# A change to a kernel

A Trainium2 kernel in raw Bass. Each change is traced through the code before it is run; then its result is given, and at the end why.

## The inputs

From the reference program:

~~~python
kernel_name = 'mk_conv_seq_d2_conv_nchw384_r2_936206'
~~~

The reference program's inputs, by name, type and shape:

~~~text
x: float32 [32, 192, 32, 32]
L0_conv_qkv_w: float32 [192, 576]
L0_conv_qkv_b: float32 [576]
L0_conv_proj_w: float32 [192, 192]
L0_conv_proj_b: float32 [192]
L0_conv_rel_bias: float32 [225, 12]
L0_conv_norm1_g: float32 [192]
L0_conv_norm1_b: float32 [192]
L0_conv_norm2_g: float32 [192]
L0_conv_norm2_b: float32 [192]
L0_conv_fc1_w: float32 [192, 768]
L0_conv_fc1_b: float32 [768]
L0_conv_fc2_w: float32 [768, 192]
L0_conv_fc2_b: float32 [192]
L1_conv_gamma1: float32 [192]
L1_conv_beta1: float32 [192]
L1_conv_w_qkv: float32 [192, 576]
L1_conv_b_qkv: float32 [576]
L1_conv_w_proj: float32 [192, 192]
L1_conv_b_proj: float32 [192]
L1_conv_gamma2: float32 [192]
L1_conv_beta2: float32 [192]
L1_conv_w_fc1: float32 [192, 768]
L1_conv_b_fc1: float32 [768]
L1_conv_w_fc2: float32 [768, 192]
L1_conv_b_fc2: float32 [192]
~~~

## The kernel

This version passes the check below. Parts that the changes do not touch are left out, as marked.

~~~python
from contextlib import ExitStack
import concourse.bass as bass
from concourse import mybir
F32 = mybir.dt.float32
F16 = mybir.dt.float16
BF16 = mybir.dt.bfloat16
ALU = mybir.AluOpType
ACT = mybir.ActivationFunctionType
AX = mybir.AxisListType
IMAGES, C, SIDE = 32, 192, 32
HEADS, HD = 12, 16
PAIRS = HEADS // 2
WS, SHIFT = 8, 4
WIN = WS * WS
TOK = 2 * WIN
TILES = SIDE * SIDE // TOK
LAYERS = 2
STEPS = LAYERS * TILES
GROUP = 4
PHASES = STEPS // GROUP
HID = 4 * C
HC = HID // 128
CB = 64
WSCALE = 64.0
UNSCALE = 1.0 / WSCALE
QSCALE = HD ** -0.5
VW = HD + 1
CREDIT = 4
FIRST, LAST = 4, 4 + STEPS
EPS = 1e-5
KINDS = 4
REGIONS = 4
def visit(n):
    layer, group = ((1, 1), (0, 1), (1, 0), (0, 0))[n // GROUP % PHASES]
    return layer, group * GROUP + n % GROUP
def visit_in_layer(n):
    layer, _ = visit(n)
    return (n + (0 if layer else GROUP)) // (2 * GROUP) * GROUP + n % GROUP
def mlp_phase(s):
    return (s - FIRST) // GROUP - 1, (s - FIRST) % GROUP
def window_pieces(t):
    i, jp = t // 2, t % 2
    rows = [(0, WS, WS * i + SHIFT)] if i < 3 else [(0, SHIFT, SIDE - SHIFT), (SHIFT, SHIFT, 0)]
    cols = [(0, 2, 0, WS, SHIFT)] if jp == 0 else [
        (0, 1, 0, WS, 2 * WS + SHIFT), (1, 1, 0, SHIFT, SIDE - SHIFT), (1, 1, SHIFT, SHIFT, 0)]
    return [(w0, nw, r0, nr, c0, nc, row, col) for r0, nr, row in rows for w0, nw, c0, nc, col in cols]
def box_pairs(t, tile_view, image_view):
    tv = tile_view.rearrange("p k (w r c) -> p k w r c", w=2, r=WS)
    iv = image_view.rearrange("p k (r c) -> p k r c", r=SIDE)
    out = []
    for w0, nw, r0, nr, c0, nc, row, col in window_pieces(t):
        if nw == 2:
            for k in range(2):
                out.append((tv[:, k, :, r0:r0 + nr, :],
                            iv[:, k, row:row + nr, col:col + 2 * WS].rearrange("p r (w c) -> p w r c", w=2)))
        else:
            out.append((tv[:, :, w0, r0:r0 + nr, c0:c0 + nc], iv[:, :, row:row + nr, col:col + nc]))
    return out
def swin_program(nc, x, layers, rel_bias, ident_in, q_mask_in, k_mask_in, out):
    H2 = C // 2
    with ExitStack() as ctx:
        def sb(name, shape, dt):
            return ctx.enter_context(nc.sbuf_tensor(name, shape, dt))
        def sem(name):
            return ctx.enter_context(nc.semaphore(name))
        banks = [ctx.enter_context(nc.psum_tensor(f"bank{i}", [128, 512], F32)) for i in range(4)]
        ps_s = ctx.enter_context(nc.psum_tensor("ps_s", [128, 2, 512], F32))
        ps_t = ctx.enter_context(nc.psum_tensor("ps_t", [128, 2, 512], F32))
        ps_tr, ps_o, ps_qk, ps_v = banks
# ... lines 70 to 73 left out
        ident16 = sb("ident16", [128, 128], F16)
        pair_ident = sb("pair_ident", [128, 128], F16)
        neg_ident = sb("neg_ident", [128, 128], BF16)
        ones_row = sb("ones_row", [1, 128], F32)
        q_mask = sb("q_mask", [128, REGIONS], F32)
        k_mask = sb("k_mask", [128, KINDS + 1, REGIONS], F32)
        rel = sb("rel", [128, WIN, HEADS], F32)
# ... lines 81 to 87 left out
        rowsum = sb("rowsum", [1, 2 * C], F32)
        w_qkv = [sb(f"w_qkv{l}", [128, 4, 3 * C], F16) for l in range(LAYERS)]
        w_proj = [sb(f"w_proj{l}", [128, 4, C], F16) for l in range(LAYERS)]
        w_fc1 = [sb(f"w_fc1{l}", [128, 4, HID], F16) for l in range(LAYERS)]
        w_fc2 = [sb(f"w_fc2{l}", [128, 2, HC, C], F16) for l in range(LAYERS)]
        row16 = sb("row16", [1, 2 * C], F16)
        b_proj = [sb(f"b_proj{l}", [128, C], F32) for l in range(LAYERS)]
        b_fc1 = [sb(f"b_fc1{l}", [128, HC], F32) for l in range(LAYERS)]
        b_fc2 = [sb(f"b_fc2{l}", [128, C], F32) for l in range(LAYERS)]
        x_img = sb("x_img", [H2, 2, SIDE * SIDE], F32)
        x_win = sb("x_win", [H2, 2, SIDE * SIDE], F32)
        y_img = sb("y_img", [H2, 2, SIDE * SIDE], F32)
        x_new = sb("x_new", [128, GROUP, C], F32)
        x_mid = sb("x_mid", [128, GROUP, C], F32)
        x_tok = sb("x_tok", [128, TILES, C], F32)
        bn6 = sb("bn6", [128, 2, 2, 6], F32)
        mv = sb("mv", [128, 2, 2, 2], F32)
        nmean = sb("nmean", [128, 2, 2], F32)
        vare = sb("vare", [128, 2, 2], F32)
# ... lines 107 to 124 left out
        ot = sb("ot", [128, 2, 3, TOK], F16)
# ... lines 126 to 130 left out
        folded = sem("folded")
        made = sem("made")
        dve_chain = sem("dve_chain")
        tables = sem("tables")
        pool_chain = sem("pool_chain")
        COUNT = {name: STEPS for name in (
            "bn1a bn1 ln1a ln1b ln1 bias1 hi1 lo1 tr1 xt_done qk_mm v_mm mask_set qk_hi qk_lo v_hi v_lo tqk q_evac "
            "k_evac s_mm max_done shift exp_done tp p_hi p_lo pv o_evac inv_done o_norm o_hi o_lo to ot_done "
            "pr resid1 bn2a bn2 ln2a ln2b ln2 bias2 hi2 lo2 tr2 ht_done fc2 resid2").split()}
        AHEAD = dict.fromkeys(COUNT, GROUP)
        COUNT |= {name: PHASES * HC for name in ("fc1", "gelu", "h_hi", "h_lo")}
        AHEAD |= {name: HC for name in ("fc1", "gelu", "h_hi", "h_lo")}
# ... lines 143 to 145 left out
        S = {name: sem(name) for name in COUNT}
# ... lines 147 to 149 left out
        def when(eng, it, name, n):
            eng.wait_ge(S[name], it * COUNT[name] + (n + 1 + AHEAD[name] + CREDIT))
        def stream(n, which):
            layer, t = visit(n)
            return x_tok[:, t, :] if layer else (x_new, x_mid)[which][:, t % GROUP, :]
        def run(eng, slot):
            for s in range(-2 * GROUP, FIRST):
                slot(0, s, lambda n: n >= -GROUP)
            with eng.Fori(0, IMAGES) as it:
                for s in range(FIRST, LAST):
                    slot(it, s, lambda n: True)
            for s in range(LAST, STEPS + GROUP + 8):
                slot(IMAGES - 1, s, lambda n: n < STEPS + GROUP)
        def v_places(n, par, w, part):
            src = ps_v[w * WIN:(w + 1) * WIN, 0:C].rearrange("p (g a d) -> p g a d", a=2, d=HD)[:, :, par]
            return src, v_blk[par * 64:par * 64 + 64, n % 2, part, :, par, w, 0:HD]
        block = ctx.enter_context(nc.Block())
        A, B = slice(CB, C), slice(0, CB)
# ... lines 168 to 171 left out
            def twice(v, a, n):
                return bass.AP(tensor=v.tensor, offset=v.offset + a, ap=[[0, 2], [n, CB], [1, n]])
            def column(v, a):
                return v[a:a + 128].rearrange("(c a) -> c a", a=1)
# ... lines 176 to 212 left out
            def next_image(it):
                sp.wait_ge(x_ordered, 2 * it + 2)
                following = (it + 1) % IMAGES
                sp.dma_start(x_img[:, :, :], x[following if isinstance(it, int) else sp.snap(following)]
                             .rearrange("(k p) h w -> p k (h w)", k=2)).then_inc(x_loaded, 16)
            def store(image):
                sp.dma_start(out[image].rearrange("(k p) h w -> p k (h w)", k=2), y_img[:, :, :])\
                    .then_inc(y_stored, 16)
# ... lines 221 to 229 left out
        W_DMAS = [7, 2, 3, 1]
        @block.tensor
        def _(pe):
# ... lines 233 to 236 left out
            for l in range(LAYERS):
                sA1, sB1 = cols[:, l, 1, 0:1], cols[0:CB, l, 1, 1:2]
                sA2, sB2 = cols[:, l, 3, 0:1], cols[0:CB, l, 3, 1:2]
                pe.wait_ge(norm_in[l], 16 * 8)
                pe.wait_ge(w_in[4 * l], 16 * W_DMAS[0])
                pe.wait_ge(made, 1 + 4 * l)
                mm(ps_qk[0:1, 0:2 * C], sA1, stage[:, 0, 0, 0:2 * C], start=True, stop=False)
                mm(ps_qk[0:1, 0:2 * C], sB1, stage[0:CB, 0, 1, 0:2 * C], start=False, stop=True)
                for j, cs in enumerate((slice(2 * C + CB, 3 * C), slice(2 * C, 2 * C + CB))):
                    m = cs.stop - cs.start
                    mm(ps_v[0:m, j:j + 1], stage[:, 0, 0, cs], sA1, start=True, stop=False)
                    last = mm(ps_v[0:m, j:j + 1], stage[0:CB, 0, 1, cs], sB1, start=False, stop=True)
                last.then_inc(folded, 1)
                pe.wait_ge(w_in[4 * l + 1], 16 * W_DMAS[1])
                pe.wait_ge(made, 2 + 4 * l)
                mm(ps_o[0:1, 0:C], vcol[:, 0:1], stage[:, 1, 0, 0:C], start=True, stop=False)
                mm(ps_o[0:1, 0:C], vcol[0:CB, 1:2], stage[0:CB, 1, 1, 0:C], start=False, stop=True).then_inc(folded, 1)
                pe.wait_ge(w_in[4 * l + 2], 16 * W_DMAS[2])
                for m in range(HC):
                    cs = slice(m * 128, (m + 1) * 128)
                    mm(ps_s[:, 0, m:m + 1], stage[:, 0, 0, cs], sA2, start=True, stop=False)
                    last = mm(ps_s[:, 0, m:m + 1], stage[0:CB, 0, 1, cs], sB2, start=False, stop=True)
                last.then_inc(folded, 1)
                pe.wait_ge(made, 3 + 4 * l)
                mm(ps_t[:, 0, 0:2 * C], ones_row[:, :], rowsum[:, :], start=True, stop=True).then_inc(folded, 1)
            pe.wait_ge(made, 1 + 4 * LAYERS)
            pe.wait_ge(tables, 1)
            def slot(it, s, live):
                def ge(name, n):
                    when(pe, it, name, n)
                def take_tr(reader, n):
                    ge(*tr_reader)
                    tr_reader[:] = [reader, n]
                def contract(dst, w, lhs_tile, n0, n1, last_block=1):
                    for i, (blk, part) in enumerate(((0, 0), (2, 0), (0, 1), (1, 2), (last_block, 3))):
                        last = mm(dst, lhs_tile(blk), w[:, part, n0:n1], start=(i == 0), stop=(i == 4))
                    return last
                def transpose3(dst16, src):
                    nc.tensor.transpose(dst16[:, 0:TOK], src[:, 0, A], ident16[:, :])
                    for part in range(2):
                        nc.tensor.transpose(dst16[part * CB:(part + 1) * CB, TOK:2 * TOK], src[:, part, B], ident16[:, :])
                    return nc.tensor.transpose(dst16[:, 2 * TOK:3 * TOK], src[:, 1, A], ident16[:, :])
                def x_transpose(n):
                    layer, t = visit(n)
                    take_tr("x_in", visit_in_layer(n))
                    if t % GROUP == 0:
                        pe.wait_ge(x_ordered, 2 * (it + (n + GROUP) // STEPS) + t // GROUP + 1)
                    for k in range(2):
                        last = nc.tensor.transpose(ps_tr[:, k * H2:(k + 1) * H2], x_win[:, k, t * TOK:(t + 1) * TOK],
                                                   ident[0:H2, 0:H2])
                    last.then_inc(S["xtr"], 1)
                def norm1_transpose(n):
                    take_tr("xt_done", n)
                    if s == FIRST:
                        ge("y_ready", -1)
                    ge("lo1", n)
                    transpose3(ps_tr16, xs[:, 0, n % 2]).then_inc(S["tr1"], 1)
                def qk_product(n):
                    layer, t = visit(n)
                    ge("resid1", n - 4)
                    ge("xt_done", n)
                    contract(ps_qk[:, 0:2 * C], w_qkv[layer], lambda b: xt[:, n % 2, b, :], 0, 2 * C,
                             last_block=3).then_inc(S["qk_mm"], 1)
                def v_product(n):
                    layer, t = visit(n)
                    if in_v is not None:
                        ge("resid2", in_v)
                    else:
                        ge("v_lo", n - 1)
                    contract(ps_v[:, 0:C], w_qkv[layer], lambda b: xt[:, n % 2, b, :], 2 * C, 3 * C)\
                        .then_inc(S["v_mm"], 1)
                def qk_transpose(n):
                    ge("p_lo", n - 2)
                    ge("qk_lo", n)
                    ge("mask_set", n)
                    for qk_half in range(2):
                        for g in range(PAIRS):
                            h = qk_half * HEADS + 2 * g
                            last = nc.tensor.transpose(ps_t16[qk_half][:, g * TOK:(g + 1) * TOK],
                                                       qk[:, n % 2, h:h + 2].rearrange("p h s d -> p (h s d)"),
                                                       ident16[:, :])
                    last.then_inc(S["tqk"], 1)
# ... lines 319 to 341 left out
                def shift_scores(n):
                    ge("max_done", n)
                    for par in range(2):
                        last = mm(ps_s[:, par, 0:PAIRS * WIN].rearrange("p (g k) -> p g k", g=PAIRS), neg_ident[:, :],
                                  smax[:, n % 2, par, :].unsqueeze(2).broadcast_to([128, PAIRS, WIN]),
                                  start=False, stop=True, skip_group_check=True)
                    last.then_inc(S["shift"], 1)
                def p_transpose(n):
                    if not live(n + 1):
                        ge("p_lo", n - 1)
                    ge("exp_done", n)
                    for g in range(PAIRS):
                        last = nc.tensor.transpose(ps_t[:, g // 3, (g % 3) * TOK:(g % 3 + 1) * TOK],
                                                   p_tok[:, n % 2, g].rearrange("p a k -> p (a k)"), ident[:, :])
                    last.then_inc(S["tp"], 1)
                def pv_product(n):
                    ge("ot_done", n - 1)
                    ge("v_lo", n)
                    ge("p_lo", n)
                    for g in range(PAIRS):
                        for i, (ps, vs) in enumerate(((0, 0), (0, 1), (1, 0))):
                            last = mm(ps_o[:, g * 4 * VW:(g + 1) * 4 * VW], pt[:, n % 2, ps, g, :],
                                      v_blk[:, n % 2, vs, g].rearrange("p a w d -> p (a w d)"),
                                      start=(i == 0), stop=(i == 2))
                    last.then_inc(S["pv"], 1)
                def o_transpose(n):
                    q, at = mlp_phase(s - 1)
                    if q >= -1 and at == 1:
                        ge("resid2", q * GROUP + 1)
                    ge("o_lo", n)
                    transpose3(ps_o16, os[:, n % 2]).then_inc(S["to"], 1)
                def projection(n):
                    layer, t = visit(n)
                    if live(n + 3):
                        ge("qk_lo", n + 3)
                    else:
                        ge("resid1", n - 1)
                    ge("ot_done", n)
                    contract(ps_qk[:, 0:C], w_proj[layer], lambda b: ot[:, n % 2, b, :], 0, C)\
                        .then_inc(S["pr"], 1)
                def norm2_transpose(n):
                    take_tr("ht_done", n)
                    ge("lo2", n)
                    transpose3(ps_tr16, xs[:, 1, n % 2]).then_inc(S["tr2"], 1)
                def hidden(m):
                    layer, _ = visit(p * GROUP)
                    u = p * HC + m
                    if m == 0:
                        ge("ht_done", p * GROUP + GROUP - 1)
                        ge("exp_done", min(s - 1, end))
                    if m >= 2:
                        ge("gelu", u - 2)
                    for i, (part, blk) in enumerate(((0, 0), (0, 2), (1, 0), (2, 1), (3, 1))):
                        last = mm(ps_s[:, u % 2, :], w_fc1[layer][:, part, m * 128:(m + 1) * 128],
                                  ht[:, p % 2, blk, :], start=(i == 0), stop=(i == 4))
                    last.then_inc(S["fc1"], 1)
                def mlp_out(n, bank):
                    layer, t = visit(n)
                    tok = slice((t % GROUP) * TOK, (t % GROUP + 1) * TOK)
                    if n % GROUP == 0:
                        ge("h_lo", p * HC + HC - 1)
                    for m in range(HC):
                        for i, (hs, ws) in enumerate(((0, 0), (0, 1), (1, 0))):
                            last = mm(bank[:, 0:C], hid16[:, hs, m, tok], w_fc2[layer][:, ws, m, :],
                                      start=(m == 0 and i == 0), stop=(m == HC - 1 and i == 2))
                    last.then_inc(S["fc2"], 1)
                def y_transpose(n):
                    layer, t = visit(n)
                    take_tr("y_ready", visit_in_layer(n))
                    ge("resid2", n)
                    for k in range(2):
                        last = nc.tensor.transpose(ps_tr[0:H2, k * TOK:(k + 1) * TOK], x_tok[:, t, k * H2:(k + 1) * H2],
                                                   ident[:, :])
                    last.then_inc(S["otr"], 1)
# ... lines 416 to 482 left out
                def ge(name, n):
                    when(act, it, name, n)
                def x_evac(n):
                    ge("xtr", visit_in_layer(n))
                    copy(stream(n, 0), ps_tr[:, 0:C], ACT.Copy).then_inc(S["x_in"], 1)
                def norm2_hi(n):
                    ge("ln2", n)
                    ge("tr2", n - 2)
                    copy(xs[:, 1, n % 2, 0, :], xn[:, 1, n % 2, :], ACT.Copy).then_inc(S["hi2"], 1)
                def xt_evac(n):
                    ge("tr1", n)
                    copy(xt[:, n % 2, 0:3].rearrange("p b t -> p (b t)"), ps_tr16[:, 0:3 * TOK], ACT.Copy)
                    copy(xt[0:CB, n % 2, 3, :], ps_tr16[0:CB, TOK:2 * TOK], ACT.Copy)\
                        .then_inc(S["xt_done"], 1)
                def ht_evac(n):
                    ge("tr2", n)
                    copy(ht[:, n // GROUP % 2, :, (n % GROUP) * TOK:(n % GROUP + 1) * TOK],
                         ps_tr16[:, 0:3 * TOK].rearrange("p (b t) -> p b t", b=3), ACT.Copy).then_inc(S["ht_done"], 1)
                def qk_hi(n):
                    ge("qk_mm", n)
                    for i, places in enumerate((slice(0, 2), slice(0, 3, 2))):
                        src = ps_qk[:, i * C:(i + 1) * C].rearrange("p (h d) -> p h d", d=HD).unsqueeze(2)
                        last = copy(qk[:, n % 2, i * HEADS:(i + 1) * HEADS, places, :],
                                    src.broadcast_to([128, HEADS, 2, HD]), ACT.Copy, scale=UNSCALE)
                    last.then_inc(S["qk_hi"], 1)
                def v_hi(n):
                    ge("v_mm", n)
                    for par in range(2):
                        for w in range(2):
                            src, dst = v_places(n, par, w, 0)
                            last = copy(dst, src, ACT.Copy, scale=UNSCALE)
                    last.then_inc(S["v_hi"], 1)
                def k_evac(n):
                    ge("tqk", n)
                    copy(kt[:, n % 2].rearrange("p g t -> p (g t)"), ps_t16[1][:, 0:PAIRS * TOK], ACT.Copy)\
                        .then_inc(S["k_evac"], 1)
                def exp(n):
                    ge("shift", n)
                    nc.scalar.activation(p_tok[:, n % 2].rearrange("p g a k -> p a g k"),
                                         ps_s[:, :, 0:PAIRS * WIN].rearrange("p a (g k) -> p a g k", g=PAIRS),
                                         ACT.Exp).then_inc(S["exp_done"], 1)
                def p_hi(n):
                    ge("tp", n)
                    copy(pt[:, n % 2, 0].rearrange("p (b g) t -> p b (g t)", b=2), ps_t[:, :, 0:3 * TOK], ACT.Copy)\
                        .then_inc(S["p_hi"], 1)
                def o_evac(n):
                    ge("pv", n)
                    for w in range(2):
                        rows = slice(w * WIN, (w + 1) * WIN)
                        src = ps_o[rows, 0:4 * PAIRS * VW].rearrange("p (h w d) -> p h w d", w=2, d=VW)[:, :, w]
                        last = copy(o_raw[rows, n % 2], src, ACT.Copy)
                    last.then_inc(S["o_evac"], 1)
                def gelu(m):
                    layer, _ = visit(p * GROUP)
                    u = p * HC + m
                    ge("fc1", u)
                    ge("h_lo", u - 2)
                    nc.scalar.activation(hid[:, u % 2, :], ps_s[:, u % 2, :], ACT.Gelu, bias=b_fc1[layer][:, m:m + 1],
                                         scale=UNSCALE).then_inc(S["gelu"], 1)
                def load_exp():
                    ge("exp_loaded", p - 1)
                    nc.scalar.activation(spare[:, :], half[0:1, :], ACT.Exp).then_inc(S["exp_loaded"], 1)
                def y_evac(n):
                    layer, t = visit(n)
                    ge("otr", visit_in_layer(n))
                    if t == 0:
                        act.wait_ge(y_stored, it * 16 + 16)
                    tile = ps_tr[0:H2, 0:2 * TOK].rearrange("p (k t) -> p k t", k=2)
                    for win, img in box_pairs(t, tile, y_img[:, :, :]):
                        last = copy(img, win, ACT.Copy)
                    last.then_inc(S["y_ready"], 1)
# ... lines 554 to 602 left out
        @block.vector
        def _(dve):
            v = nc.vector
            for name in ("bn1a", "bn1", "qk_lo", "v_lo", "q_evac", "max_done", "p_lo", "inv_done",
                         "ot_done", "resid1", "bn2a", "bn2", "lo2", "h_lo", "resid2"):
                dve.sem_inc(S[name], CREDIT)
            steps = [0]
            def link(ins):
                steps[0] += 1
                ins.then_inc(dve_chain, 1)
                dve.wait_ge(dve_chain, steps[0])
            v.memset(xt[CB:128, :, 3, :], 1.0)
            v.memset(ones_row[:, :], 1.0)
            v.memset(half[:, :], -0.5)
            v.memset(x_tok[:, :, :].rearrange("p t c -> p (t c)"), 0.0)
            v.memset(qk[:, :].rearrange("p r h s d -> p (r h s d)"), 0.0)
            link(v.memset(v_blk[:, :].rearrange("p r s g a w d -> p (r s g a w d)"), 0.0))
            for par in range(2):
                for r in range(2):
                    v.memset(v_blk[par * 64:par * 64 + 64, r, 0, :, par, :, HD:VW], 1.0)
            dve.wait_ge(const_in[0], 16)
            for w in range(2):
                v.tensor_tensor(pair_ident[:, w * WIN:(w + 1) * WIN], ident[:, 0:WIN], ident[:, WIN:TOK], ALU.add)
            link(v.tensor_copy(ident16[:, :], ident[:, :]))
            v.tensor_scalar(neg_ident[:, :], ident[:, :], -1.0, None, ALU.mult).then_inc(made, 1)
            def split(hi, lo, src):
                link(v.tensor_copy(hi, src))
                link(v.tensor_tensor(lo, src, hi, ALU.subtract))
            def make_weight(w, place, n, gain, q_cols=0):
                for ab in range(2):
                    for c0, c1, s in ((0, q_cols, WSCALE * QSCALE), (q_cols, n, WSCALE)):
                        if c1 > c0:
                            src, dst = stage[:, place, ab, c0:c1], scaled[:, ab, c0:c1]
                            if gain is None:
                                link(v.tensor_scalar(dst, src, s, None, ALU.mult))
                            else:
                                link(v.tensor_scalar(dst, src, gain[:, ab:ab + 1], s, ALU.mult, ALU.mult))
                    split(w[:, 2 * ab, 0:n], w[:, 2 * ab + 1, 0:n], scaled[:, ab, 0:n])
            for l in range(LAYERS):
                dve.wait_ge(norm_in[l], 16 * 8)
                dve.wait_ge(w_in[4 * l], 16 * W_DMAS[0])
                make_weight(w_qkv[l], 0, 3 * C, cols[:, l, 0, :], q_cols=C)
                dve.wait_ge(folded, 4 * l + 1)
                link(v.tensor_tensor(row[:, 0:2 * C], row[:, 0:2 * C], ps_qk[0:1, 0:2 * C], ALU.add))
                link(v.tensor_scalar(row[:, 0:C], row[:, 0:C], WSCALE * QSCALE, None, ALU.mult))
                link(v.tensor_scalar(row[:, C:2 * C], row[:, C:2 * C], WSCALE, None, ALU.mult))
# ... lines 649 to 652 left out
                link(v.tensor_tensor(vcol[:, 0:1], vcol[:, 0:1], ps_v[:, 0:1], ALU.add))
                v.tensor_tensor(vcol[0:CB, 1:2], vcol[0:CB, 1:2], ps_v[0:CB, 1:2], ALU.add).then_inc(made, 1)
                dve.wait_ge(w_in[4 * l + 1], 16 * W_DMAS[1])
                make_weight(w_proj[l], 1, C, None)
                dve.wait_ge(folded, 4 * l + 2)
                link(v.tensor_tensor(rowsum[:, 0:C], row[:, 3 * C:4 * C], ps_o[0:1, 0:C], ALU.add))
                v.tensor_copy(rowsum[:, C:2 * C], row[:, 4 * C:5 * C]).then_inc(made, 1)
                dve.wait_ge(w_in[4 * l + 2], 16 * W_DMAS[2])
                make_weight(w_fc1[l], 0, HID, cols[:, l, 2, :])
                dve.wait_ge(folded, 4 * l + 3)
                v.tensor_tensor(b_fc1[l][:, :], b_fc1[l][:, :], ps_s[:, 0, 0:HC], ALU.add).then_inc(made, 1)
                dve.wait_ge(w_in[4 * l + 3], 16 * W_DMAS[3])
                flat = stage[:, 1].rearrange("p a n -> p (a n)")[:, 0:HC * C]
                flat2 = scaled[:, :, :].rearrange("p a n -> p (a n)")[:, 0:HC * C]
                link(v.tensor_scalar(flat2, flat, WSCALE, None, ALU.mult))
                split(w_fc2[l][:, 0].rearrange("p m c -> p (m c)"), w_fc2[l][:, 1].rearrange("p m c -> p (m c)"), flat2)
                dve.wait_ge(folded, 4 * l + 4)
                link(v.tensor_copy(b_proj[l][:, :], ps_t[:, 0, 0:C]))
                v.tensor_copy(b_fc2[l][:, :], ps_t[:, 0, C:2 * C]).then_inc(made, 1)
            def slot(it, s, live):
                def ge(name, n):
                    when(dve, it, name, n)
                def statistics(n, which):
                    a = "12"[which]
                    layer, _ = visit(n)
                    if which == 1:
                        ge("resid1", n)
                    elif layer == 0:
                        ge("x_in", visit_in_layer(n))
                    elif n >= STEPS - GROUP or s >= FIRST:
                        ge("resid2", n - 3 * GROUP)
                    v.bn_stats(bn6[:, which, n % 2, :], stream(n, which)).then_inc(S[f"bn{a}a"], 1)
                def mean_variance(n, which):
                    a = "12"[which]
                    ge(f"bn{a}a", n)
                    ge("ln" + a, n - 2)
                    dve.nop(nofuse=True)
                    v.bn_aggr(mv[:, which, n % 2, :], bn6[:, which, n % 2, :]).then_inc(S["bn" + a], 1)
                def norm_lo(n):
                    ge("hi2", n)
                    v.tensor_tensor(xs[:, 1, n % 2, 1, :], xn[:, 1, n % 2, :], xs[:, 1, n % 2, 0, :],
                                    ALU.subtract).then_inc(S["lo2"], 1)
                def qk_lo(n):
                    ge("qk_hi", n)
                    for i, place in enumerate((2, 1)):
                        heads = slice(i * HEADS, (i + 1) * HEADS)
                        last = v.scalar_tensor_tensor(
                            out=qk[:, n % 2, heads, place, :],
                            in0=ps_qk[:, i * C:(i + 1) * C].rearrange("p (h d) -> p h d", d=HD), scalar=UNSCALE,
                            in1=qk[:, n % 2, heads, 0, :], op0=ALU.mult, op1=ALU.subtract)
                    last.then_inc(S["qk_lo"], 1)
                def v_lo(n):
                    ge("v_hi", n)
                    for par in range(2):
                        for w in range(2):
                            src, dst = v_places(n, par, w, 1)
                            last = v.scalar_tensor_tensor(out=dst, in0=src, scalar=UNSCALE,
                                                          in1=v_places(n, par, w, 0)[1],
                                                          op0=ALU.mult, op1=ALU.subtract)
                    last.then_inc(S["v_lo"], 1)
                def q_evac(n):
                    ge("tqk", n)
                    v.tensor_copy(qt[:, n % 2].rearrange("p g t -> p (g t)"), ps_t16[0][:, 0:PAIRS * TOK])\
                        .then_inc(S["q_evac"], 1)
                def row_max(n):
                    ge("s_mm", n)
                    v.tensor_reduce(smax[:, n % 2], ps_s[:, :, 0:PAIRS * WIN].rearrange("p a (g k) -> p a g k", g=PAIRS),
                                    AX.X, ALU.max).then_inc(S["max_done"], 1)
                def p_lo(n):
                    ge("p_hi", n)
                    v.tensor_tensor(pt[:, n % 2, 1].rearrange("p (b g) t -> p b (g t)", b=2), ps_t[:, :, 0:3 * TOK],
                                    pt[:, n % 2, 0].rearrange("p (b g) t -> p b (g t)", b=2), ALU.subtract)\
                        .then_inc(S["p_lo"], 1)
                def inverse_sums(n):
                    ge("o_evac", n)
                    v.reciprocal(o_inv[:, n % 2, :], o_raw[:, n % 2, :, HD]).then_inc(S["inv_done"], 1)
                def ot_evac(n):
                    ge("to", n)
                    v.tensor_copy(ot[:, n % 2].rearrange("p b t -> p (b t)"), ps_o16[:, 0:3 * TOK])\
                        .then_inc(S["ot_done"], 1)
                def residual(n, src, out, old, product, bias, done):
                    ge(product, n)
                    ge(bias, n)
                    v.scalar_tensor_tensor(out=out, in0=src, scalar=UNSCALE, in1=old,
                                           op0=ALU.mult, op1=ALU.add).then_inc(S[done], 1)
                def attention_residual(n):
                    residual(n, ps_qk[:, 0:C], stream(n, 1), stream(n, 0), "pr", "bias1", "resid1")
                def mlp_residual(n, bank):
                    residual(n, bank[:, 0:C], x_tok[:, visit(n)[1], :], stream(n, 1), "fc2", "bias2", "resid2")
                def hidden_lo(m):
                    u = p * HC + m
                    ge("gelu", u)
                    ge("h_hi", u)
                    v.tensor_tensor(hid16[:, 1, m, :], hid[:, u % 2, :], hid16[:, 0, m, :], ALU.subtract)\
                        .then_inc(S["h_lo"], 1)
                p, place = mlp_phase(s)
                mlp = p >= -1
# ... lines 750 to 758 left out
                if mlp and place == 1 and live(s + 2):
                    statistics(s + 2, 0)
                    mean_variance(s + 2, 0)
                if live(s - 4) and hid_slot:
                    norm_lo(s - 4)
                if hid_slot:
                    hidden_lo(0)
# ... lines 766 to 791 left out
                    statistics(n, which)
                for n, which in norms:
                    mean_variance(n, which)
            run(dve, slot)
        @block.gpsimd
        def _(pool):
            g_ = nc.gpsimd
            for name in ("mask_set", "ln1a", "ln1b", "ln1", "bias1", "hi1", "lo1", "o_norm", "o_hi", "o_lo", "ln2a", "ln2b", "ln2", "bias2", "h_hi"):
                pool.sem_inc(S[name], CREDIT)
            def order_tile(t):
                for win, img in box_pairs(t, x_win[:, :, t * TOK:(t + 1) * TOK], x_img[:, :, :]):
                    last = g_.tensor_scalar(win, img, 1.0, 0.0, ALU.mult, ALU.add)
                if t % GROUP == GROUP - 1:
                    last.then_inc(x_ordered, 1)
            ORDERED = {4: (0, 1), 5: (2, 3), 12: (4, 5, 6), 13: (7,)}
            def order_tiles(it, s):
                if ORDERED[s][0] % GROUP == 0:
                    when(pool, it, "xtr", ORDERED[s][0] + GROUP - 1)
                if s == FIRST:
                    pool.wait_ge(x_loaded, it * 16 + 32)
                pool.nop(nofuse=True)
                for t in ORDERED[s]:
                    order_tile(t)
# ... lines 815 to 817 left out
            steps = [0]
            def link(ins):
                steps[0] += 1
                ins.then_inc(pool_chain, 1)
                pool.wait_ge(pool_chain, steps[0])
# ... lines 823 to 830 left out
            pool.wait_ge(const_in[1], 2 * 16)
            pool.wait_ge(made, 1)
            for r in range(2):
                last = g_.tensor_scalar(qk[:, r, 0:HEADS, 3, 0:REGIONS],
                                        q_mask[:, :].unsqueeze(1).broadcast_to([128, HEADS, REGIONS]),
                                        1.0, 0.0, ALU.mult, ALU.add)
            last.then_inc(tables, 1)
            pool.wait_ge(made, 1 + 4 * LAYERS)
            def slot(it, s, live):
                def ge(name, n):
                    when(pool, it, name, n)
                def set_mask(n):
                    layer, t = visit(n)
                    kind = 2 * (t // 2 == 3) + t % 2 if layer == 0 else KINDS
                    ge("tqk", n - 2)
                    pool.nop(nofuse=True)
                    g_.tensor_scalar(qk[:, n % 2, HEADS:2 * HEADS, 3, 0:REGIONS],
                                     k_mask[:, kind, :].unsqueeze(1).broadcast_to([128, HEADS, REGIONS]),
                                     1.0, 0.0, ALU.mult, ALU.add).then_inc(S["mask_set"], 1)
                def scale(n, which):
                    a, r = "12"[which], n % 2
                    ge("bn" + a, n)
                    pool.nop(nofuse=True)
                    g_.tensor_scalar(nmean[:, which, r:r + 1], mv[:, which, r, 0:1], -1.0, 0.0, ALU.mult, ALU.add)
                    g_.tensor_scalar(vare[:, which, r:r + 1], mv[:, which, r, 1:2], EPS, 1.0, ALU.add, ALU.mult)\
                        .then_inc(S[f"ln{a}a"], 1)
                    ge(f"ln{a}a", n)
                    g_.tensor_tensor(rstd[:, which, r:r + 1], vare[:, which, r:r + 1], half[:, :], ALU.pow)\
                        .then_inc(S[f"ln{a}b"], 1)
                def apply(n, which):
                    a, r = "12"[which], n % 2
                    ge(f"ln{a}b", n)
                    ge("lo" + a, n - 2)
                    pool.nop(nofuse=True)
                    g_.tensor_scalar(xn[:, which, r, :], stream(n, which), nmean[:, which, r:r + 1],
                                     rstd[:, which, r:r + 1], ALU.add, ALU.mult).then_inc(S["ln" + a], 1)
                    if which == 0:
                        ge("tr1", n - 2)
                        pool.nop(nofuse=True)
                        g_.tensor_scalar(xs[:, 0, r, 0, :], stream(n, 0), nmean[:, 0, r:r + 1], rstd[:, 0, r:r + 1],
                                         ALU.add, ALU.mult).then_inc(S["hi1"], 1)
                def add_bias(n, which):
                    bias = (b_proj, b_fc2)[which][visit(n)[0]]
                    g_.tensor_tensor(stream(n, which), stream(n, which), bias[:, :], ALU.add)\
                        .then_inc(S["bias" + "12"[which]], 1)
                def o_norm(n):
                    ge("inv_done", n)
                    for dst, done in ((o_tok[:, n % 2, :], "o_norm"), (os[:, n % 2, 0, :], "o_hi")):
                        g_.tensor_tensor(dst.rearrange("p (h d) -> p h d", d=HD), o_raw[:, n % 2, :, 0:HD],
                                         o_inv[:, n % 2, :].unsqueeze(2).broadcast_to([128, HEADS, HD]), ALU.mult)\
                            .then_inc(S[done], 1)
                def o_lo(n):
                    ge("o_hi", n)
                    g_.tensor_tensor(os[:, n % 2, 1, :], o_tok[:, n % 2, :], os[:, n % 2, 0, :], ALU.subtract)\
                        .then_inc(S["o_lo"], 1)
                def norm1_lo(n):
                    ge("hi1", n)
                    g_.tensor_tensor(xs[:, 0, n % 2, 1, :], xn[:, 0, n % 2, :], xs[:, 0, n % 2, 0, :],
                                     ALU.subtract).then_inc(S["lo1"], 1)
                def hidden_hi(m):
                    u = p * HC + m
                    ge("gelu", u)
                    pool.nop(nofuse=True)
                    g_.tensor_scalar(hid16[:, 0, m, :], hid[:, u % 2, :], 1.0, 0.0, ALU.mult, ALU.add)\
                        .then_inc(S["h_hi"], 1)
                p, place = mlp_phase(s)
                hid_slot = p >= -1 and place == 0
                if live(s + 1):
                    set_mask(s + 1)
                if live(s - 4):
                    scale(s - 4, 1)
                    apply(s - 4, 1)
                    add_bias(s - 4, 1)
                if hid_slot:
                    hidden_hi(0)
                    hidden_hi(1)
# ... lines 907 to 910 left out
                    if live(s + 2):
                        apply(s + 2, 0)
                    hidden_hi(4)
                    if live(s + 2):
                        add_bias(s + 2, 0)
                    hidden_hi(5)
                elif live(s + 2):
                    scale(s + 2, 0)
                    apply(s + 2, 0)
                    add_bias(s + 2, 0)
                if live(s - 2):
                    o_norm(s - 2)
                if live(s + 2):
# ... lines 924 to 929 left out
_BLOCKS = [
# ... lines 931 to 937 left out
def _constants(np):
# ... lines 939 to 941 left out
    q_mask[np.arange(TOK), np.tile(2 * (r >= SHIFT) + (c >= SHIFT), 2)] = 1.0
# ... lines 943 to 953 left out
def kernel(**inputs):
# ... lines 955 to 962 left out
    for name, a in given.items():
        a = _np.ascontiguousarray(a)
        arrays[f"in_{name}_dram"] = a
        args[name] = nc.dram_tensor(f"in_{name}_dram", a.shape, _mybir.dt.from_np(a.dtype), kind="ExternalInput").ap()
    out = nc.dram_tensor("out_0_dram", (IMAGES, C, SIDE, SIDE), _mybir.dt.float32, kind="ExternalOutput").ap()
# ... lines 968 to 973 left out
~~~

## The check

Each version is built for the chip and then run in the instruction-level simulator with its race detector on. The run must end, and the outputs must be finite and agree with the reference within bounds. A version can fail by a data race, a semaphore race, a deadlock, NaN or inf, wrong values, a read of memory that it has not written, or a refusal by the build. The simulator fills memory that was never written with NaN and refuses most reads of bytes that still belong to an earlier tile.

## Change 1, to the kernel above

~~~diff
--- before.py
+++ after.py
@@ -74,7 +74,7 @@
         ident16 = sb("ident16", [128, 128], F16)
         pair_ident = sb("pair_ident", [128, 128], F16)
         neg_ident = sb("neg_ident", [128, 128], BF16)
-        ones_row = sb("ones_row", [1, 128], F32)
+        bias_ones = sb("bias_ones", [128, TOK], F16)
         q_mask = sb("q_mask", [128, REGIONS], F32)
         k_mask = sb("k_mask", [128, KINDS + 1, REGIONS], F32)
         rel = sb("rel", [128, WIN, HEADS], F32)
@@ -91,9 +91,8 @@
         w_fc1 = [sb(f"w_fc1{l}", [128, 4, HID], F16) for l in range(LAYERS)]
         w_fc2 = [sb(f"w_fc2{l}", [128, 2, HC, C], F16) for l in range(LAYERS)]
         row16 = sb("row16", [1, 2 * C], F16)
-        b_proj = [sb(f"b_proj{l}", [128, C], F32) for l in range(LAYERS)]
+        b_out = [sb(f"b_out{l}", [128, 2, C], F16) for l in range(LAYERS)]
         b_fc1 = [sb(f"b_fc1{l}", [128, HC], F32) for l in range(LAYERS)]
-        b_fc2 = [sb(f"b_fc2{l}", [128, C], F32) for l in range(LAYERS)]
         x_img = sb("x_img", [H2, 2, SIDE * SIDE], F32)
         x_win = sb("x_win", [H2, 2, SIDE * SIDE], F32)
         y_img = sb("y_img", [H2, 2, SIDE * SIDE], F32)
@@ -134,9 +133,9 @@
         tables = sem("tables")
         pool_chain = sem("pool_chain")
         COUNT = {name: STEPS for name in (
-            "bn1a bn1 ln1a ln1b ln1 bias1 hi1 lo1 tr1 xt_done qk_mm v_mm mask_set qk_hi qk_lo v_hi v_lo tqk q_evac "
+            "bn1a bn1b bn1 ln1b ln1 hi1 lo1 tr1 xt_done qk_mm v_mm mask_set qk_hi qk_lo v_hi v_lo tqk q_evac "
             "k_evac s_mm max_done shift exp_done tp p_hi p_lo pv o_evac inv_done o_norm o_hi o_lo to ot_done "
-            "pr resid1 bn2a bn2 ln2a ln2b ln2 bias2 hi2 lo2 tr2 ht_done fc2 resid2").split()}
+            "pr resid1 bn2a bn2b bn2 ln2b ln2 hi2 lo2 tr2 ht_done fc2 resid2").split()}
         AHEAD = dict.fromkeys(COUNT, GROUP)
         COUNT |= {name: PHASES * HC for name in ("fc1", "gelu", "h_hi", "h_lo")}
         AHEAD |= {name: HC for name in ("fc1", "gelu", "h_hi", "h_lo")}
@@ -257,8 +256,6 @@
                     mm(ps_s[:, 0, m:m + 1], stage[:, 0, 0, cs], sA2, start=True, stop=False)
                     last = mm(ps_s[:, 0, m:m + 1], stage[0:CB, 0, 1, cs], sB2, start=False, stop=True)
                 last.then_inc(folded, 1)
-                pe.wait_ge(made, 3 + 4 * l)
-                mm(ps_t[:, 0, 0:2 * C], ones_row[:, :], rowsum[:, :], start=True, stop=True).then_inc(folded, 1)
             pe.wait_ge(made, 1 + 4 * LAYERS)
             pe.wait_ge(tables, 1)
             def slot(it, s, live):
@@ -267,9 +264,11 @@
                 def take_tr(reader, n):
                     ge(*tr_reader)
                     tr_reader[:] = [reader, n]
-                def contract(dst, w, lhs_tile, n0, n1, last_block=1):
+                def contract(dst, w, lhs_tile, n0, n1, last_block=1, bias=None):
+                    if bias is not None:
+                        mm(dst, bias_ones[:, :], bias, start=True, stop=False)
                     for i, (blk, part) in enumerate(((0, 0), (2, 0), (0, 1), (1, 2), (last_block, 3))):
-                        last = mm(dst, lhs_tile(blk), w[:, part, n0:n1], start=(i == 0), stop=(i == 4))
+                        last = mm(dst, lhs_tile(blk), w[:, part, n0:n1], start=(i == 0 and bias is None), stop=(i == 4))
                     return last
                 def transpose3(dst16, src):
                     nc.tensor.transpose(dst16[:, 0:TOK], src[:, 0, A], ident16[:, :])
@@ -377,7 +376,7 @@
                     else:
                         ge("resid1", n - 1)
                     ge("ot_done", n)
-                    contract(ps_qk[:, 0:C], w_proj[layer], lambda b: ot[:, n % 2, b, :], 0, C)\
+                    contract(ps_qk[:, 0:C], w_proj[layer], lambda b: ot[:, n % 2, b, :], 0, C, bias=b_out[layer][:, 0, :])\
                         .then_inc(S["pr"], 1)
                 def norm2_transpose(n):
                     take_tr("ht_done", n)
@@ -400,10 +399,11 @@
                     tok = slice((t % GROUP) * TOK, (t % GROUP + 1) * TOK)
                     if n % GROUP == 0:
                         ge("h_lo", p * HC + HC - 1)
+                    mm(bank[:, 0:C], bias_ones[:, :], b_out[layer][:, 1, :], start=True, stop=False)
                     for m in range(HC):
                         for i, (hs, ws) in enumerate(((0, 0), (0, 1), (1, 0))):
                             last = mm(bank[:, 0:C], hid16[:, hs, m, tok], w_fc2[layer][:, ws, m, :],
-                                      start=(m == 0 and i == 0), stop=(m == HC - 1 and i == 2))
+                                      start=False, stop=(m == HC - 1 and i == 2))
                     last.then_inc(S["fc2"], 1)
                 def y_transpose(n):
                     layer, t = visit(n)
@@ -603,8 +603,8 @@
         @block.vector
         def _(dve):
             v = nc.vector
-            for name in ("bn1a", "bn1", "qk_lo", "v_lo", "q_evac", "max_done", "p_lo", "inv_done",
-                         "ot_done", "resid1", "bn2a", "bn2", "lo2", "h_lo", "resid2"):
+            for name in ("bn1a", "bn1b", "bn1", "qk_lo", "v_lo", "q_evac", "max_done", "p_lo", "inv_done",
+                         "ot_done", "resid1", "bn2a", "bn2b", "bn2", "lo2", "h_lo", "resid2"):
                 dve.sem_inc(S[name], CREDIT)
             steps = [0]
             def link(ins):
@@ -612,7 +612,11 @@
                 ins.then_inc(dve_chain, 1)
                 dve.wait_ge(dve_chain, steps[0])
             v.memset(xt[CB:128, :, 3, :], 1.0)
-            v.memset(ones_row[:, :], 1.0)
+            link(v.memset(bias_ones[:, :], 0.0))
+            for p0 in (0, 32):
+                v.memset(bias_ones[p0:p0 + 1, :], 1.0)
+            for l in range(LAYERS):
+                v.memset(b_out[l][:, :, :].rearrange("p a c -> p (a c)"), 0.0)
             v.memset(half[:, :], -0.5)
             v.memset(x_tok[:, :, :].rearrange("p t c -> p (t c)"), 0.0)
             v.memset(qk[:, :].rearrange("p r h s d -> p (r h s d)"), 0.0)
@@ -642,7 +646,7 @@
                 dve.wait_ge(norm_in[l], 16 * 8)
                 dve.wait_ge(w_in[4 * l], 16 * W_DMAS[0])
                 make_weight(w_qkv[l], 0, 3 * C, cols[:, l, 0, :], q_cols=C)
-                dve.wait_ge(folded, 4 * l + 1)
+                dve.wait_ge(folded, 3 * l + 1)
                 link(v.tensor_tensor(row[:, 0:2 * C], row[:, 0:2 * C], ps_qk[0:1, 0:2 * C], ALU.add))
                 link(v.tensor_scalar(row[:, 0:C], row[:, 0:C], WSCALE * QSCALE, None, ALU.mult))
                 link(v.tensor_scalar(row[:, C:2 * C], row[:, C:2 * C], WSCALE, None, ALU.mult))
@@ -654,21 +658,23 @@
                 v.tensor_tensor(vcol[0:CB, 1:2], vcol[0:CB, 1:2], ps_v[0:CB, 1:2], ALU.add).then_inc(made, 1)
                 dve.wait_ge(w_in[4 * l + 1], 16 * W_DMAS[1])
                 make_weight(w_proj[l], 1, C, None)
-                dve.wait_ge(folded, 4 * l + 2)
+                dve.wait_ge(folded, 3 * l + 2)
                 link(v.tensor_tensor(rowsum[:, 0:C], row[:, 3 * C:4 * C], ps_o[0:1, 0:C], ALU.add))
                 v.tensor_copy(rowsum[:, C:2 * C], row[:, 4 * C:5 * C]).then_inc(made, 1)
                 dve.wait_ge(w_in[4 * l + 2], 16 * W_DMAS[2])
                 make_weight(w_fc1[l], 0, HID, cols[:, l, 2, :])
-                dve.wait_ge(folded, 4 * l + 3)
+                dve.wait_ge(folded, 3 * l + 3)
                 v.tensor_tensor(b_fc1[l][:, :], b_fc1[l][:, :], ps_s[:, 0, 0:HC], ALU.add).then_inc(made, 1)
                 dve.wait_ge(w_in[4 * l + 3], 16 * W_DMAS[3])
                 flat = stage[:, 1].rearrange("p a n -> p (a n)")[:, 0:HC * C]
                 flat2 = scaled[:, :, :].rearrange("p a n -> p (a n)")[:, 0:HC * C]
                 link(v.tensor_scalar(flat2, flat, WSCALE, None, ALU.mult))
                 split(w_fc2[l][:, 0].rearrange("p m c -> p (m c)"), w_fc2[l][:, 1].rearrange("p m c -> p (m c)"), flat2)
-                dve.wait_ge(folded, 4 * l + 4)
-                link(v.tensor_copy(b_proj[l][:, :], ps_t[:, 0, 0:C]))
-                v.tensor_copy(b_fc2[l][:, :], ps_t[:, 0, C:2 * C]).then_inc(made, 1)
+                link(v.tensor_scalar(rowsum[:, :], rowsum[:, :], WSCALE, None, ALU.mult))
+                link(v.tensor_copy(row16[:, :], rowsum[:, :]))
+                link(v.tensor_copy(b_out[l][0:1, :, :].rearrange("p a c -> p (a c)"), row16[:, :]))
+                v.tensor_tensor(b_out[l][32:33, :, :].rearrange("p a c -> p (a c)"), rowsum[:, :], row16[:, :],
+                                ALU.subtract).then_inc(made, 1)
             def slot(it, s, live):
                 def ge(name, n):
                     when(dve, it, name, n)
@@ -685,9 +691,15 @@
                 def mean_variance(n, which):
                     a = "12"[which]
                     ge(f"bn{a}a", n)
-                    ge("ln" + a, n - 2)
+                    v.bn_aggr(mv[:, which, n % 2, :], bn6[:, which, n % 2, :]).then_inc(S[f"bn{a}b"], 1)
+                def centre(n, which):
+                    a, r = "12"[which], n % 2
+                    ge(f"bn{a}b", n)
+                    ge(("hi1", "ln2")[which], n - 2)
                     dve.nop(nofuse=True)
-                    v.bn_aggr(mv[:, which, n % 2, :], bn6[:, which, n % 2, :]).then_inc(S["bn" + a], 1)
+                    v.tensor_scalar(nmean[:, which, r:r + 1], mv[:, which, r, 0:1], -1.0, None, ALU.mult)
+                    v.tensor_scalar(vare[:, which, r:r + 1], mv[:, which, r, 1:2], EPS, None, ALU.add)\
+                        .then_inc(S["bn" + a], 1)
                 def norm_lo(n):
                     ge("hi2", n)
                     v.tensor_tensor(xs[:, 1, n % 2, 1, :], xn[:, 1, n % 2, :], xs[:, 1, n % 2, 0, :],
@@ -730,15 +742,14 @@
                     ge("to", n)
                     v.tensor_copy(ot[:, n % 2].rearrange("p b t -> p (b t)"), ps_o16[:, 0:3 * TOK])\
                         .then_inc(S["ot_done"], 1)
-                def residual(n, src, out, old, product, bias, done):
+                def residual(n, src, out, old, product, done):
                     ge(product, n)
-                    ge(bias, n)
                     v.scalar_tensor_tensor(out=out, in0=src, scalar=UNSCALE, in1=old,
                                            op0=ALU.mult, op1=ALU.add).then_inc(S[done], 1)
                 def attention_residual(n):
-                    residual(n, ps_qk[:, 0:C], stream(n, 1), stream(n, 0), "pr", "bias1", "resid1")
+                    residual(n, ps_qk[:, 0:C], stream(n, 1), stream(n, 0), "pr", "resid1")
                 def mlp_residual(n, bank):
-                    residual(n, bank[:, 0:C], x_tok[:, visit(n)[1], :], stream(n, 1), "fc2", "bias2", "resid2")
+                    residual(n, bank[:, 0:C], x_tok[:, visit(n)[1], :], stream(n, 1), "fc2", "resid2")
                 def hidden_lo(m):
                     u = p * HC + m
                     ge("gelu", u)
@@ -759,6 +770,7 @@
                 if mlp and place == 1 and live(s + 2):
                     statistics(s + 2, 0)
                     mean_variance(s + 2, 0)
+                    centre(s + 2, 0)
                 if live(s - 4) and hid_slot:
                     norm_lo(s - 4)
                 if hid_slot:
@@ -792,11 +804,13 @@
                     statistics(n, which)
                 for n, which in norms:
                     mean_variance(n, which)
+                for n, which in norms:
+                    centre(n, which)
             run(dve, slot)
         @block.gpsimd
         def _(pool):
             g_ = nc.gpsimd
-            for name in ("mask_set", "ln1a", "ln1b", "ln1", "bias1", "hi1", "lo1", "o_norm", "o_hi", "o_lo", "ln2a", "ln2b", "ln2", "bias2", "h_hi"):
+            for name in ("mask_set", "ln1b", "ln1", "hi1", "lo1", "o_norm", "o_hi", "o_lo", "ln2b", "ln2", "h_hi"):
                 pool.sem_inc(S[name], CREDIT)
             def order_tile(t):
                 for win, img in box_pairs(t, x_win[:, :, t * TOK:(t + 1) * TOK], x_img[:, :, :]):
@@ -851,10 +865,6 @@
                     a, r = "12"[which], n % 2
                     ge("bn" + a, n)
                     pool.nop(nofuse=True)
-                    g_.tensor_scalar(nmean[:, which, r:r + 1], mv[:, which, r, 0:1], -1.0, 0.0, ALU.mult, ALU.add)
-                    g_.tensor_scalar(vare[:, which, r:r + 1], mv[:, which, r, 1:2], EPS, 1.0, ALU.add, ALU.mult)\
-                        .then_inc(S[f"ln{a}a"], 1)
-                    ge(f"ln{a}a", n)
                     g_.tensor_tensor(rstd[:, which, r:r + 1], vare[:, which, r:r + 1], half[:, :], ALU.pow)\
                         .then_inc(S[f"ln{a}b"], 1)
                 def apply(n, which):
@@ -869,10 +879,6 @@
                         pool.nop(nofuse=True)
                         g_.tensor_scalar(xs[:, 0, r, 0, :], stream(n, 0), nmean[:, 0, r:r + 1], rstd[:, 0, r:r + 1],
                                          ALU.add, ALU.mult).then_inc(S["hi1"], 1)
-                def add_bias(n, which):
-                    bias = (b_proj, b_fc2)[which][visit(n)[0]]
-                    g_.tensor_tensor(stream(n, which), stream(n, which), bias[:, :], ALU.add)\
-                        .then_inc(S["bias" + "12"[which]], 1)
                 def o_norm(n):
                     ge("inv_done", n)
                     for dst, done in ((o_tok[:, n % 2, :], "o_norm"), (os[:, n % 2, 0, :], "o_hi")):
@@ -900,7 +906,6 @@
                 if live(s - 4):
                     scale(s - 4, 1)
                     apply(s - 4, 1)
-                    add_bias(s - 4, 1)
                 if hid_slot:
                     hidden_hi(0)
                     hidden_hi(1)
@@ -911,13 +916,10 @@
                     if live(s + 2):
                         apply(s + 2, 0)
                     hidden_hi(4)
-                    if live(s + 2):
-                        add_bias(s + 2, 0)
                     hidden_hi(5)
                 elif live(s + 2):
                     scale(s + 2, 0)
                     apply(s + 2, 0)
-                    add_bias(s + 2, 0)
                 if live(s - 2):
                     o_norm(s - 2)
                 if live(s + 2):
~~~

### Trace

1. Hunks in order.
   - Buffers: `ones_row` goes. `bias_ones` [128,128] F16 comes. `b_proj` and `b_fc2` become `b_out[l]` [128,2,192] F16.
   - `COUNT`: `ln1a ln2a bias1 bias2` go, `bn1b bn2b` come.
   - PE setup: `wait_ge(made, 3 + 4*l)` and the `ones_row` matmul into `ps_t` go, so `folded` gets 3 increments a layer.
   - PE slots: `contract` takes `bias`, `projection` passes `b_out[..][:, 0, :]`, and `mlp_out` opens with a bias matmul into `bank`.
   - DVE setup: credits for the new names, memsets of `bias_ones` and `b_out`, `folded` waits at `3*l+k`, and a scaled hi/lo split of `rowsum`.
   - DVE slots: `mean_variance` signals `bn?b`; `centre` writes `nmean` and `vare` and signals `bn?`; `residual` drops the bias wait.
   - Pool: the `nmean`/`vare` ops, `add_bias` and their credits go.

2. Space and semaphores. Per partition, `bias_ones` is 256 bytes against 512, and `b_out` is 768 bytes a layer against 1536, so space shrinks. Four semaphore names leave and two come.

3. `folded` by hand. PE increments after the v column, after the proj row and after the fc1 columns. Layer 0 gives 1, 2, 3 and layer 1 gives 4, 5, 6. DVE waits for 1, 2, 3 and then `3*1+1`=4, 5, 6. The counts agree. The SP lines that reload `stage` are left out; the printed lines show no other `folded` user.

4. `made` by hand. `neg_ident` gives 1; in layer 0 `vcol` gives 2, `rowsum` 3, `b_fc1` 4 and the `b_out` low row 5. PE's layer 1 starts with `wait_ge(made, 1 + 4*l)`=5, and all slots start after 9. Did the removed wait for 3 protect anything but its own matmul? The next PE instruction in layer 0 then waits for 5, which covers 3.

5. Who writes `bias_ones` before PE reads it? `link(v.memset(bias_ones[:, :], 0.0))` completes before the two one-partition memsets at partitions 0 and 32. These are followed on the in-order DVE by the linked `v_blk` memset. PE's first read follows `made` >= 9. Every row other than 0 and 32 is zero, not unwritten.

6. Who writes `b_out`? It is zeroed for both layers, and many linked instructions later the code does `tensor_scalar(rowsum*WSCALE)`, `row16` = fp16(rowsum), row 0 = `row16`, row 32 = `rowsum - row16`. The first three are linked, so each same-engine read after write has its semaphore, which the Trainium skill's Vector page says the DRAIN alone does not give. The `rowsum` copy with `then_inc(made)` carries no link of its own, but the linked instructions of `make_weight` follow it in the FIFO and are waited on. All 128 rows of `b_out` are finite before the last `made`.

7. Is the row-32 subtraction legal? Both inputs start at partition 0 in SBUF, so the two-quadrant hazard of the Trainium skill's Vector page is not met. The output starts at partition 32. `v_lo` already reads partitions `w*64` and writes `par*64`, so a shifted output is an established form. Shapes are [1,384] on every operand.

8. Values. The bias matmul gives 1·hi + 1·lo for each token, that is 64·bias to fp16-pair precision. `w_proj` and `w_fc2` carry `WSCALE`, and `residual` multiplies by `UNSCALE` = 1/64, so the bias comes back at its true size. Before, `add_bias(n, 0)` ran after `apply(n, 0)`, so the bias entered the residual only and not the norm; adding it in PSUM gives the same sum. `rowsum` is scaled after the last product that used it unscaled, and the next layer rewrites both halves.

9. PSUM flags. In `contract` with a bias, the bias matmul has `start=True` and the five others have `start=(i == 0 and bias is None)` = False, the last with `stop`. Without a bias the flags are as before. In `mlp_out` the bias matmul starts, all 18 others accumulate, and `m=5, i=2` stops. The Trainium skill's PSUM page says the first matmul of a group clears the written bits; here that one covers the same 128×192 outputs. Is the bank free that early? The bias matmul comes after `ge("ot_done", n)` or the `h_lo` wait, exactly where the former first matmul stood.

10. The removed `ge(bias, n)`. Under layer 1 `stream(n, 0)` and `stream(n, 1)` are the same `x_tok` tile, so does `attention_residual` overwrite it while Pool still reads it? The last Pool read increments `hi1`. Then `norm1_lo` waits `hi1(n)`, PE waits `lo1(n)`, ACT waits `tr1(n)`, `qk_product` waits `xt_done(n)`, and `pr(n)` comes later in the attention chain. DVE waits `pr(n)`, so the read is over.

11. The same for `bias2`. Pool reads `stream(n, 1)` up to `ln2`; then `hi2`, `lo2`, `tr2`, `ht_done`, and `hidden(0)` waits `ht_done` of the group's last tile, then `gelu`, `h_lo`, `fc2`. `mlp_residual` waits `fc2(n)`. Pool no longer writes any stream, so the other stream writers lose one competitor. DVE's own RAW on `stream(n, 0)` rests on the waits of `statistics`, which stay.

12. `mv` loses its `ln?(n-2)` wait. Its only remaining reader is `centre` on DVE; `centre(n-2)` is issued before `bn_stats(n)`, whose increment `bn?a(n)` is waited for before `bn_aggr(n)`. `centre(n)` waits `bn?b(n)` before reading `mv`, so that RAW is semaphored.

13. `nmean` and `vare` now go DVE to Pool. WAR: Pool's last reader of slot `r` for `which=0` is the `xs` write that signals `hi1`, and `centre` waits `hi1(n-2)`; for `which=1` the last reader signals `ln2`, which is waited. `vare` is read by the `pow`, and `apply` waits `ln?b` before those signals. RAW: Pool waits `bn?(n)`, raised by the second of two in-order DVE instructions, so `nmean` is covered too. `rstd` is rewritten by Pool only after `bn?(n)`, which follows those same reads.

14. First trips. For n=-4, `ge("hi1", -6)` asks for -6+1+4+4=3, within the credit of 4. `ge("bn1b", -4)` asks for 5, credit 4 plus the increment just issued. Inside the loop each image adds 16 to each, matching `it * COUNT`. `bn1b` and `bn2b` are in the credit list and in `COUNT`; no printed line still names `ln1a`, `ln2a`, `bias1` or `bias2`. Each new semaphore is raised by DVE alone.

15. Can `hi1(n-2)` in place of `ln1(n-2)` close a cycle? At place 1, `centre(s+2, 0)` waits `hi1(s)`, issued by Pool in slot s-2. That needs `tr1(s-2)`, which needs `lo1(s-2)` from Pool's slot s-4. Pool's slot s-2 also needs `bn2` of tile s-6, which DVE raises in slot s-3. After a hidden slot, the apply sits behind `hidden_hi`, whose `gelu` depends on that slot's own work; the old `ln1` wait had that position too. The new part is only `tr1(n-4)`, which `set_mask` paces through older `tqk` values. The exact PE slot list and `norms` are left out, so this is closed only to the printed pacing, with slots to spare.

16. Instruction neighbours. `centre` has two waits followed by `dve.nop(nofuse=True)`; `mean_variance` now has a single wait before `bn_aggr`; Pool's `scale` keeps its nop before the `pow`. `residual` has one wait fewer.

17. Weighing. No printed line yields a certain fault. The riskiest new access is DVE's rewriting of `nmean` and `vare` while Pool may read them, closed by `ge(("hi1", "ln2")[which], n - 2)`. Residual risk lies in the unseen slot order and SP setup waits. The forecast is that the run ends with values in agreement.

Verdict before the run: it passes the check (chance of passing: 86 in 100).

### Result

The version passed the check.

## Why change 1 passed

A near version failed with a data race:

~~~text
RaceCondition: Single-core race (core 0)
WRITE(nmean) without proper synchronization with prior op READ(nmean) which is Pool instruction #101, but this WRITE is only synchronized with Pool instructions through #100.
Prior Instruction I-6475 :  PL TensorScalarPtr out=[dt.float16@xs_set:[[1536, 128], [1, 192]]] in=[dt.float32@x_new_set:[[768, 128], [1, 192]], dt.float32@nmean_set:[[4, 128], [1, 1]], dt.float32@rstd_set:[[4, 128], [1, 1]]] op0=AluOpType.add reverse0=False op1=AluOpType.mult reverse1=False apply_transpose=False is_tensor_scalar_addr=False is_scalar_tensor_tensor=False is_tensor_tensor_scan=False negate_second_output=False  update:S[hi1]++1
[cut]
~~~

From that version to this one:

~~~diff
--- before.py
+++ after.py
@@ -696,5 +696,5 @@
                     a, r = "12"[which], n % 2
                     ge(f"bn{a}b", n)
-                    ge("ln" + a, n - 2)
+                    ge(("hi1", "ln2")[which], n - 2)
                     dve.nop(nofuse=True)
                     v.tensor_scalar(nmean[:, which, r:r + 1], mv[:, which, r, 0:1], -1.0, None, ALU.mult)
~~~

The place most easily broken is the hand-over of `nmean` and `vare`. In the kernel before the change Pool both wrote and read them, and waits kept a rewrite behind the reads: `norm1_lo` waited `hi1(n)` on Pool, and DVE raised `bn2(n)` only after its wait for `ln2(n-2)`. Now DVE's `centre(n)` rewrites slot `n % 2`, so it must wait for Pool's last read of tile n-2.

For `which == 0`, `apply` reads `nmean` twice: first for `xn`, which increments `ln1`, then for `xs[:, 0, r, 0, :]`, which increments `hi1`. For `which == 1` there is only the read that increments `ln2`. Hence `ge(("hi1", "ln2")[which], n - 2)`.

The near version waited on `ln1` instead. Its message names the unordered pair: the DVE write of `nmean` against the Pool read with `update:S[hi1]++1`, instruction #101, ordered only through #100, likely the `xn` write. The second read could still be pending, held by `ge("tr1", n - 2)`.

The deciding rule comes from the code and the message: a cross-engine rewrite must come behind the reader's last read, by a wait for that read's increment or for one on a later compute instruction or drain of that engine, or through a chain of waits that follows it, as with `pr(n)` in step 10. The other direction holds too: `bn1`/`bn2` are raised by the `vare` write, after `nmean` on in-order DVE. What the race would do on a chip is not run.

The trace in hindsight. Step 13 decided it: it found that the last `which=0` read signals `hi1`, which is the pair in the near version's message.

Step 4 is false in "The next PE instruction in layer 0 then waits for 5": layer 1 first waits on `norm_in` and `w_in`, and `made` >= 5 comes third; its conclusion stands. Step 8 is false in "after the last product that used it unscaled": with the `ones_row` matmul removed, no printed product reads `rowsum`.

Step 15 rested on left-out lines. Its pacing argument is weak: Pool's `set_mask` in that slot waits for `tqk(n-5)`, which the printed lines do not show to imply `tr1(n-4)`, since PE's slot order is left out. The pass settles that doubt, and the unseen SP waits of step 3, for the simulator.

To carry over. When small per-tile statistics move from the engine that reads them to another engine, list every read of the slot and wait on the increment of the last one, separately for each variant of the reader.
